# A change to a kernel

A Trainium2 kernel in raw Bass. Each change is traced through the code before it is run; then its result is given, and at the end why.

## The inputs

From the reference program:

~~~python
kernel_name = 'mk_recurrent_d1_jaxref_r4_c70a21'
~~~

The reference program's inputs, by name, type and shape:

~~~text
L0_attn_x: float32 [4, 1024, 256]
L0_attn_W_q: float32 [256, 256]
L0_attn_W_k: float32 [256, 256]
L0_attn_W_v: float32 [256, 256]
L0_attn_W_o: float32 [256, 256]
L0_ffn_wqkv: float32 [2, 256, 1536]
L0_ffn_q_scale: float32 [2, 64]
L0_ffn_k_scale: float32 [2, 64]
L0_ffn_wo: float32 [2, 512, 256]
L0_ffn_ln_g: float32 [2, 256]
L0_ffn_ln_b: float32 [2, 256]
L0_ffn_w1: float32 [2, 256, 1364]
L0_ffn_b1: float32 [2, 1364]
L0_ffn_w2: float32 [2, 682, 256]
L0_ffn_b2: float32 [2, 256]
~~~

## The kernel

This version passes the check below. Parts that the changes do not touch are left out, as marked.

~~~python
import numpy as np
import concourse.bass as bass
from concourse import mybir
from contextlib import ExitStack
F32 = mybir.dt.float32
F32R = mybir.dt.float32r
BF16 = mybir.dt.bfloat16
ALU = mybir.AluOpType
ACT = mybir.ActivationFunctionType
AX = mybir.AxisListType
P = 128
D = 256
KD = D // P
BATCH, SEQ = 4, 1024
TOK = BATCH * SEQ
TILES = TOK // P
TPB = SEQ // P
SUP = 4
SUPERS = TILES // SUP
ST_ROWS = BATCH * (SEQ + 1)
CH, CD = 16, 16
GH = 4
CG = CH // GH
CS = CD ** -0.5
VW = 32
PAIRS = [(0, 0), (0, 1), (0, 2), (1, 0), (1, 1), (2, 0)]
SHIFT_ROW = len(PAIRS) * CD
SROWS = SHIFT_ROW + 2
SLOTS = 3
LOADS = 2 * len(PAIRS) + 1
LAYERS = 2
LH, LD = 8, 64
INNER = LH * LD
KI = INNER // P
HID = 682
HC = 6
QK_SCALE = 8.0
NEG = -1e30
WHOLE = HID // P
# ... lines 40 to 42 left out
ONE = 1
# ... lines 44 to 52 left out
    qs, ks, vin, _, _ = K.stacks
# ... lines 54 to 61 left out
        sb = lambda n, s, d: c.enter_context(nc.sbuf_tensor(n, s, d))
        ps = lambda n, s, d: c.enter_context(nc.psum_tensor(n, s, d))
        mine = []
        def sem(name):
            mine.append(c.enter_context(nc.semaphore(name)))
            return mine[-1]
        wst = sb("p1_wst", [P, KD, 768], F32)
        whi = sb("p1_whi", [P, KD, 768], F32R)
        wlo = sb("p1_wlo", [P, KD, 768], F32R)
# ... lines 71 to 76 left out
        thi = sb("p1_thi", [P, 2, KD, SUP * P], F32R)
        tlo = sb("p1_tlo", [P, 2, KD, SUP * P], F32R)
# ... lines 79 to 81 left out
        pT = ps("p1_pT", [P, KD, 512], F32)
        pQ = ps("p1_pQ", [P, 4, 512], F32)
        pV = ps("p1_pV", [P, 2, 2, D], F32)
        w_loaded, w_hi, w_split, masked = sem("p1_w_loaded"), sem("p1_w_hi"), sem("p1_w_split"), sem("p1_masked")
        x_loaded = [sem(f"p1_x_loaded{i}") for i in range(2)]
# ... lines 87 to 90 left out
        t_ready, t_hi, t_lo = sem("p1_t_ready"), sem("p1_t_hi"), sem("p1_t_lo")
# ... lines 92 to 98 left out
        block = c.enter_context(nc.Block())
        def steps(e, first, step):
            first()
            with e.Fori(0, SUPERS // 2 - 1) as it:
                for j in range(2):
                    step(it * 2 + j, j, it, False)
            step(SUPERS - 2, 0, SUPERS // 2 - 1, False)
            step(SUPERS - 1, 1, SUPERS // 2 - 1, True)
# ... lines 107 to 132 left out
            def step(s, j, it, final):
                store_xn(s, j, it)
                if not final and not (isinstance(s, int) and s >= SUPERS - 2):
                    sp.dma_start(xin[:, j], x_t[s + 2]).then_inc(x_loaded[j], 16)
                rest_of(s, j, it)
# ... lines 138 to 153 left out
            def step(s, j, it, final):
                if not final:
                    rstd_of(s + 1, 1 - j)
                for g in range(CG):
                    pool.wait_ge(part1, ONE + s * CG + g + 1)
                    pool.tensor_tensor(parts[:, g, 2], rest[:, g], parts[:, g, 1],
                                       ALU.subtract).then_inc(part2, 1)
# ... lines 161 to 177 left out
        def _(act):
            act.wait_ge(w_loaded, ONE + 32)
            act.activation(whi[:, :, :], wst[:, :, :], ACT.Copy).then_inc(w_hi, 1)
            def hi_of(s, j):
                act.wait_ge(t_ready, ONE + s + 1)
                act.activation(thi[:, j], pT[:, :, :], ACT.Copy).then_inc(t_hi, 1)
            def step(s, j, it, final):
                for g in range(CG):
                    u = s * CG + g
                    act.wait_ge(q_ready, ONE + u + 1)
                    act.wait_ge(part_stored[g], ONE + s * 16)
                    act.activation(parts[:, g, 0], pQ[:, g], ACT.Copy).then_inc(part0, 1)
                    act.wait_ge(rest_ready, ONE + CG + u + 1)
                    act.activation(parts[:, g, 1], rest[:, g], ACT.Copy).then_inc(part1, 1)
                    if g == CG - 2 and not final:
                        hi_of(s + 1, 1 - j)
            steps(act, lambda: hi_of(0, 0), step)
# ... lines 195 to 214 left out
            def lo_of(s, j):
                dve.wait_ge(t_hi, ONE + s + 1)
                dve.tensor_tensor(tlo[:, j], pT[:, :, :], thi[:, j].bitcast(F32), ALU.subtract).then_inc(t_lo, 1)
# ... lines 218 to 318 left out
        sb = lambda n, s, d: c.enter_context(nc.sbuf_tensor(n, s, d))
        ps = lambda n, s, d: c.enter_context(nc.psum_tensor(n, s, d))
        mine = []
        def sem(name):
            mine.append(c.enter_context(nc.semaphore(name)))
            return mine[-1]
# ... lines 325 to 337 left out
        pO = ps("ca_pO", [P, 512], F32)
# ... lines 339 to 347 left out
        block = c.enter_context(nc.Block())
# ... lines 349 to 374 left out
            def step(n, u, it, started, more):
                for i, k in enumerate(DIAGONAL):
                    if i == SPREAD_AT and more:
                        spread(u + 1, it)
                    for pair in range(2):
                        p = pr[:, k % 2, pair, :, 0:P]
                        pool.wait_ge(p_ready, ONE + 2 + n * 2 * NSTEP + 2 * k + pair + 1)
                        pool.sem_inc(K.passed, 1)
                        pool.affine_select(out=p, in_=p, compare_op=ALU.is_ge, fill=0.0, base=0,
                                           pattern=[[0, 2], [1, P]], channel_multiplier=-1).then_inc(cut, 1)
# ... lines 385 to 403 left out
            def step(n, u, it, started, more):
                at, _ = plan(started, more)
                if n and n - 1 + SLOTS < ITERS:
                    sp.wait_ge(s_ready, ONE + n * 2 * NSTEP)
                    load(n - 1 + SLOTS, (u - 1) % SLOTS)
                for job, kind, half in sum(at, []):
                    if kind == "out":
                        store(n - half, half, n * RJ + job + 1)
                    elif kind == "shift":
                        place_shift((u + 1) % SLOTS, n * RJ + job + 1)
# ... lines 414 to 511 left out
            def step(n, u, it, started, more):
                for k in range(NSTEP):
                    q0, w = span(k)
                    for pair in range(2):
                        act.wait_ge(s_ready, ONE + n * 2 * NSTEP + 2 * k + pair + 1)
                        act.wait_ge(pv_done, ONE + n * NSTEP + max(k - 1, 0))
                        act.activation(pr[:, k % 2, pair, :, 0:w], pS[:, pair, :, 0:w], ACT.Exp,
                                       scale=CS).then_inc(p_ready, 1)
                    if k == 0 and started:
                        copy_out(n - 1, 1)
                    if k == TPB // 2:
                        copy_out(n, 0)
# ... lines 524 to 591 left out
def load_h(sp, F, layer, X, s, j):
    r0 = (2 * layer + 1) * ST_ROWS + s * SUP * P + s * SUP // TPB + 1
    for cols, first in ((slice(0, P), r0), (slice(P, D), r0 - 1)):
        sp.dma_start(F.hh[:, j, :, cols], X[bass.ds(first, SUP * P), cols].rearrange("(n p) d -> p n d", p=P))\
          .then_inc(F.sems["h_loaded"][j], 16)
def score_place(h):
    return 2 * (h // 4) + h % 2, h // 2 % 2
def phase_window(nc, K, W, F, layer, X, wqkv, wo, qk_scales, w1):
    NW = TILES
# ... lines 601 to 603 left out
    base, masks = K.base, K.masks
    S = W.sems
    g0 = layer * NW
    def steps(e, step):
        with e.Fori(0, NW // 4 - 1) as it:
            for j in range(4):
                step(it * 4 + j, j, it)
        for j in range(4):
            step(NW - 4 + j, j, NW // 4 - 1)
# ... lines 613 to 621 left out
    with nc.Block() as block:
# ... lines 623 to 653 left out
            def step(w, j, it):
                if isinstance(w, int) and w == NW - 4:
                    start_feed()
                sp.wait_ge(S["x1_ready"], ONE + 2 + g0 + w + 1)
                sp.dma_start(X[bass.ds(stage_row(2 * layer + 1, w), P), :], x1[:, j % 2])\
                  .then_inc(S["x1_stored"][j % 2], 16)
                nxt = ahead(w, j, it, 4)
                if nxt:
                    load(*nxt)
# ... lines 663 to 667 left out
        def _(pool):
# ... lines 669 to 679 left out
            def add(w, j, it):
# ... lines 681 to 701 left out
            def step(w, j, it):
                nxt = ahead(w, j, it, 2)
                if nxt:
                    pool.wait_ge(S["pn_ready"], ONE + 2 * (g0 + w) + 2)
                rope(nxt)
            steps(pool, step)
        @block.scalar
        def _(act):
            act.dma_start(scales[:, :, :], qk_scales[layer][None].broadcast_to([P, 4, LD])).then_inc(S["w_loaded"], 16)
            act.dma_start(wo_st[:, :, :], wo[layer].rearrange("(k p) n -> p k n", p=P)).then_inc(S["w_loaded"], 16)
            def turned(w, j, it):
# ... lines 713 to 721 left out
            def exps(w, j, it, hf):
                act.wait_ge(S["max_ready"], ONE + 2 * (g0 + w) + hf + 1)
                for h in range(4 * hf, 4 * hf + 4):
                    bank, slot = score_place(h)
# ... lines 726 to 790 left out
        def _(dve):
            def split(i, lo, st, hi):
                dve.wait_ge(S["w_hi"], ONE + 4 * layer + i + 1)
                dve.tensor_tensor(lo, st, hi.bitcast(F32), ALU.subtract).then_inc(S["w_split"], 1)
            def lo_of(w, j, it):
                dve.wait_ge(S["t_hi"], ONE + g0 + w + 1)
                dve.tensor_tensor(tlo[:, j % 2], pX[:, 3, 0:D].rearrange("p (k t) -> p k t", k=KD),
                                  thi[:, j % 2].bitcast(F32), ALU.subtract).then_inc(S["t_lo"], 1)
# ... lines 799 to 884 left out
        def _(pe):
# ... lines 886 to 891 left out
            def project(w, j, it):
                pe.wait_ge(S["t_lo"], ONE + g0 + w + 1)
                for z in range(3):
# ... lines 895 to 908 left out
                    terms = [(t, m, k) for k in range(KD) for t, m in ((thi, qkv_hi), (thi, qkv_lo), (tlo, qkv_hi))]
# ... lines 910 to 933 left out
            def attend(w, j, it):
                last = min(w + 3, NW) if isinstance(w, int) else w + 3
# ... lines 936 to 955 left out
            def turn_k(w, j, it):
                last = min(w + 2, NW) if isinstance(w, int) else w + 2
# ... lines 958 to 963 left out
            def turn_q(w, j, it):
                last = min(w + 2, NW) if isinstance(w, int) else w + 2
# ... lines 966 to 969 left out
            def output(w, j, it):
                pe.wait_ge(S["ot_hi"], ONE + g0 + w + 1)
                terms = [(oth, m, k) for k in range(KI) for m in (wo_hi, wo_lo)] + [(otl, wo_hi, k) for k in range(KI)]
# ... lines 973 to 978 left out
            def score(w, j, it, hf):
# ... lines 980 to 984 left out
                for c in (2 * hf, 2 * hf + 1):
                    for r in range(2):
                        rows = slice(r * LD, (r + 1) * LD)
                        bank, slot = score_place(2 * c + r)
# ... lines 989 to 1001 left out
            pe.wait_ge(S["w_split"], ONE + 4 * layer + 4)
            pe.sem_inc(K.passed, 1)
            def step(w, j, it):
                a1, a2, a3 = (ahead(w, j, it, n) for n in (1, 2, 3))
                if a2:
                    project(*a2)
                attend(w, j, it)
                if a3:
                    turn_h(*a3)
                if a1:
                    score(*a1, 0)
# ... lines 1013 to 1019 stand in the diff
    (w2_st, w2_hi, w2_lo, b1a, b1g, lng, lnb, b2t, hh, xr, stt, mv, ve, rstd, hn, hf, thi, tlo, gl, af,
     ahi, alo, xb, x2, pT, pH, pO) = F.tensors
# ... lines 1022 to 1037 stand in the diff
        half = slice(3 * P * part, (3, WHOLE)[part] * P)
        return w[:, :, 0:TAIL_COL].rearrange("p k (z c) -> p k z c", z=2)[:, :, :, half]
    with nc.Block() as block:
        @block.sync
        def _(sp):
            def load(dst, src, columns=False, sem="w_loaded"):
                sp.dma_start(dst, src, allow_slow_non_contiguous=columns).then_inc(S[sem], 16)
            def row(stage, s):
                return stage * ST_ROWS + s * N + s * SUP // TPB + 1
            load(lng[:, :], ln_g[layer].rearrange("(k p) -> p k", p=P), True, sem="ln_loaded")
            load(lnb[:, :], ln_b[layer].rearrange("(k p) -> p k", p=P), True, sem="ln_loaded")
# ... lines 1049 to 1059 left out
            def load_x(s, j):
                sp.dma_start(xr[:, j], X[bass.ds(row(2 * layer + 1, s), N), :].rearrange("(n p) d -> p n d", p=P))\
                  .then_inc(S["x_loaded"][j], 16)
            def store(s, j):
                sp.wait_ge(S["x2_ready"], ONE + 2 + SUP * (g0 + s + 1))
                sp.dma_start(X[bass.ds(row(2 * layer + 2, s), N), :].rearrange("(n p) d -> p n d", p=P), x2[:, j])\
                  .then_inc(S["x2_stored"][j], 16)
            load_x(0, 0)
# ... lines 1068 to 1073 stand in the diff
                    load_h(sp, F, layer, X, s + 2, j)
                store(s - 1, 1 - j)
                if within(s, 1) is not None:
                    sp.wait_ge(S["xb_ready"], ONE + g0 + s)
                    load_x(s + 1, 1 - j)
            steps(sp, step)
            for j in range(2):
                sp.wait_ge(S["x2_stored"][j], ONE + (layer + 1) * (NS // 2) * 16)
            sp.sem_inc(K.passed, 1)
        @block.gpsimd
        def _(pool):
# ... lines 1085 to 1096 left out
            def low(s, j, ch):
                u = (g0 + s) * HC + ch
                pool.wait_ge(S["a_hi"], ONE + u + 1)
                pool.tensor_tensor(alo[:, j, ch], af[:, ch % 2], ahi[:, j, ch].bitcast(F32), ALU.subtract)\
                    .then_inc(S["a_lo"], 1)
            rstd_of(0, 0)
            rstd_of(1, 1)
            def body(s, j, it):
                for ch in range(WHOLE):
                    low(s, j, ch)
                    if ch == 1 and within(s, 2) is not None:
                        rstd_of(s + 2, j)
            body(0, 0, 0)
# ... lines 1110 to 1119 stand in the diff
            for part in range(3):
                act.activation(chunks_of(w1_hi, part), chunks_of(w1_st, part), ACT.Copy).then_inc(S["w_hi"], 1)
            def turned(s, j):
                act.wait_ge(S["t_ready"], ONE + g0 + s + 1)
                act.wait_ge(S["t_lo"], ONE + g0 + s)
                for k in range(KD):
                    ins = act.activation(hf[:, k], pT[:, k], ACT.Identity, bias=lnb[:, k:k + 1], scale=lng[:, k:k + 1])
                    ins.then_inc(S["hf_ready"], 1)
                act.wait_ge(S["hf_ready"], ONE + KD * (g0 + s + 1))
                act.activation(thi[:, j], hf[:, :, :], ACT.Copy).then_inc(S["t_hi"], 1)
            def gelus(s, j, midway=lambda: None):
                for ch in range(HC):
                    if ch == HC // 2:
                        midway()
                    u = (g0 + s) * HC + ch
                    act.wait_ge(S["g_ready"], ONE + u + 1)
                    act.wait_ge(S["act_ready"], ONE + u + 1)
                    rows = slice(0, P) if ch < WHOLE else slice(GATE_ROW, GATE_ROW + TAIL)
                    act.activation(gl[rows, ch % 2], pH[rows, ch % 2, 1], ACT.Gelu, bias=b1g[rows, ch:ch + 1])\
# ... lines 1139 to 1144 stand in the diff
            act.activation(w2_hi[:, :, :], w2_st[:, :, :], ACT.Copy).then_inc(S["w_hi"], 1)
            gelus(0, 0, lambda: turned(1, 1))
            def step(s, j, it):
                if within(s, 1) is not None:
# ... lines 1149 to 1155 stand in the diff
                dve.wait_ge(S["h_loaded"][j], ONE + (layer * (NS // 2) + it + 1) * 32)
                for n in range(SUP):
                    dve.bn_stats(stt[:, j, n], hh[:, j, n]).then_inc(S["stats"], 1)
                dve.wait_ge(S["stats"], ONE + (g0 + s) * SUP + SUP)
                dve.sem_inc(K.passed, 1)
# ... lines 1161 to 1168 left out
            def lo_of(s, j):
                dve.wait_ge(S["t_hi"], ONE + g0 + s + 1)
                dve.tensor_tensor(tlo[:, j], hf[:, :, :], thi[:, j].bitcast(F32), ALU.subtract).then_inc(S["t_lo"], 1)
            def gated(s, j, ch):
# ... lines 1173 to 1175 left out
                if ch < WHOLE:
                    dve.scalar_tensor_tensor(af[:, ch % 2], pH[:, ch % 2, 0], b1a[:, ch:ch + 1], gl[:, ch % 2],
                                             ALU.add, ALU.mult).then_inc(S["act_ready"], 1)
                else:
                    rows = slice(GATE_ROW, GATE_ROW + TAIL)
                    for row0 in (0, GATE_ROW):
                        ins = dve.scalar_tensor_tensor(af[row0:row0 + TAIL, ch % 2], pH[0:TAIL, ch % 2, 1],
                                                       b1a[rows, ch:ch + 1], gl[rows, ch % 2], ALU.add, ALU.mult)
                    ins.then_inc(S["act_ready"], 1)
            def tail_low(s, j):
                u = (g0 + s) * HC + WHOLE
                rows = slice(GATE_ROW, GATE_ROW + TAIL)
# ... lines 1188 to 1201 stand in the diff
                    if within(s, 2) is not None:
                        if ch == 2:
# ... lines 1204 to 1209 stand in the diff
                dve.wait_ge(S["w_hi"], ONE + 4 * layer + part + 1)
                dve.tensor_tensor(chunks_of(w1_lo, part), chunks_of(w1_st, part), chunks_of(w1_hi, part).bitcast(F32),
                                  ALU.subtract).then_inc(S["w_split"], 1)
# ... lines 1213 to 1218 left out
            dve.wait_ge(S["w_hi"], ONE + 4 * layer + 4)
            dve.tensor_tensor(w2_lo[:, :, :], w2_st[:, :, :], w2_hi[:, :, :].bitcast(F32), ALU.subtract)\
               .then_inc(S["w_split"], 1)
# ... lines 1222 to 1228 left out
            tail_low(0, 0)
            def step(s, j, it):
                if within(s, 1) is not None:
# ... lines 1232 to 1237 stand in the diff
        def _(pe):
# ... lines 1239 to 1244 stand in the diff
                ins.then_inc(S["t_ready"], 1)
            def up(s, j, midway=lambda: None):
                pe.wait_ge(S["t_lo"], ONE + g0 + s + 1)
                for ch in range(HC):
# ... lines 1249 to 1251 left out
                    pe.wait_ge(S["act_ready"], ONE + u + 1)
                    for half in range(2) if ch < WHOLE else (1,):
                        col = half * HA + ch * P if ch < WHOLE else TAIL_COL
                        cols = slice(col, col + P)
                        terms = [(m, t, k) for k in range(KD) for m, t in ((w1_hi, thi), (w1_hi, tlo), (w1_lo, thi))]
                        for i, (m, t, k) in enumerate(terms):
# ... lines 1258 to 1265 stand in the diff
                    ts = slice(n * P, (n + 1) * P)
                    terms = [(t, m, ch) for ch in range(WHOLE) for t, m in ((ahi, w2_hi), (ahi, w2_lo), (alo, w2_hi))]
                    terms += [(ahi, w2_hi, WHOLE), (ahi, w2_lo, WHOLE)]
                    for i, (t, m, ch) in enumerate(terms):
# ... lines 1270 to 1275 stand in the diff
                pe.wait_ge(S["w_split"], ONE + 4 * layer + 3)
                turn(1, 1)
            up(0, 0, midway)
            pe.wait_ge(S["w_split"], ONE + 4 * layer + 4)
            pe.sem_inc(K.passed, 1)
            def step(s, j, it):
# ... lines 1282 to 1420 stand in the diff
    sems.update({n: [c.enter_context(nc.semaphore(f"{prefix}{n}{i}")) for i in range(k)] for n, k in rings.items()})
    return sems
def start_at_one(e, sems):
    for s in sems:
        for x in (s if isinstance(s, list) else [s]):
            e.sem_inc(x, ONE)
# ... lines 1427 to 1434 stand in the diff
        sb("xt", [P, 4, D], F32), sb("hs", [P, 4, P], F32),
        sb("thi", [P, 2, KD, P], F32R), sb("tlo", [P, 2, KD, P], F32R),
        sb("qk", [P, 2, 2 * INNER], F32), sb("sq", [P, 2 * INNER], F32),
# ... lines 1438 to 1440 left out
        sb("v", [P, 4, INNER], F32), sb("kt", [P, KI, 2, P], F32), sb("qt", [P, KI, P], F32),
        sb("sm", [P, LH, 2 * P], F32), sb("nmax", [P, LH], F32), sb("sums", [P, LH], F32), sb("rsum", [P, LH], F32),
        sb("pe", [P, LH, 2 * P], F32), sb("pn", [P, LH, 2 * P], F32), sb("pt", [P, 4, 512], F32),
# ... lines 1444 to 1451 stand in the diff
        sb("b1a", [P, HC], F32), sb("b1g", [P, HC], F32), sb("lng", [P, KD], F32), sb("lnb", [P, KD], F32),
        sb("b2t", [P, D], F32), F.hh, sb("xr", [P, 2, SUP, D], F32),
        sb("stt", [P, 2, SUP, 6], F32), sb("mv", [P, 2, SUP, 2], F32), sb("ve", [P, 2, SUP], F32),
        sb("rstd", [P, 2, SUP], F32), sb("hn", [P, 2, SUP, D], F32), sb("hf", [P, KD, N], F32),
        sb("thi", [P, 2, KD, N], F32R), sb("tlo", [P, 2, KD, N], F32R), sb("gl", [P, 2, N], F32),
# ... lines 1457 to 1462 stand in the diff
        X = nc.dram_tensor("X", [(2 * LAYERS + 1) * ST_ROWS, D], F32, kind="Internal").ap()
        QKP = nc.dram_tensor("QKP", [BATCH * CG, P, 3, SEQ], BF16, kind="Internal").ap()
        VA = nc.dram_tensor("VA", [BATCH, CG, P, TPB, GH * CD], F32, kind="Internal").ap()
        AO = nc.dram_tensor("AO", [TOK, D], F32, kind="Internal").ap()
        K = Named()
        K.passed = c.enter_context(nc.semaphore("passed"))
        K.ident = sb("ident", [P, P], F32)
        K.identb = sb("identb", [P, P], BF16)
        K.mhalf = sb("mhalf", [P, 2 * LH], F32)
        K.zeros = sb("zeros", [(2 * LAYERS + 1) * BATCH, D], F32)
        K.masks = sb("masks", [P, 3, 2 * P], F32)
        K.base = sb("base", [P, TPB, 4, LD], F32)
        WS = semaphores(c, nc, "w_", (
# ... lines 1476 to 1478 left out
            "pt_first", "pt_last", "kt_ready", "kt_copied", "qt_ready", "qt_copied", "ot_ready", "ot_hi", "ot_lo",
            "tc_ready", "qkn_ready", "s_ready", "wo_ready"), {"qkv_loaded": 3, "x_loaded": 4, "x1_stored": 2})
        FS = semaphores(c, nc, "f_", (
# ... lines 1482 to 1488 stand in the diff
        K.zeroed = zeroed = c.enter_context(nc.semaphore("zeroed"))
        with nc.Block() as block:
            @block.gpsimd
            def _(pool):
                pool.memset(K.mhalf[:, :], -0.5)
                pool.memset(K.zeros[:, :], 0.0).then_inc(made, 1)
                pool.wait_ge(made, 1)
                pool.memset(K.ident[:, :], 0.0).then_inc(made, 1)
                pool.memset(K.identb[:, :], 0.0).then_inc(made, 1)
                pool.wait_ge(made, 3)
                for t in (K.ident, K.identb):
                    pool.affine_select(out=t[:, :], in_=t[:, :], compare_op=ALU.not_equal, fill=1.0,
                                       base=0, pattern=[[-1, P]], channel_multiplier=1).then_inc(made, 1)
            @block.sync
            def _(sp):
                sp.dma_start(K.base[:, :, :, :], tables).then_inc(zeroed, 16)
                sp.wait_ge(made, 1)
                sp.dma_start(X.rearrange("(g r) d -> g r d", r=SEQ + 1)[:, 0, :], K.zeros[:, :]).then_inc(zeroed, 16)
        with ExitStack() as c1:
            K.stacks = (c1.enter_context(nc.sbuf_tensor("ca_qs", [SROWS, SLOTS, GH, SEQ], BF16)),
                        c1.enter_context(nc.sbuf_tensor("ca_ks", [SROWS, SLOTS, GH, SEQ], BF16)),
                        c1.enter_context(nc.sbuf_tensor("ca_vin", [P, SLOTS, TPB, GH * CD], F32)),
                        c1.enter_context(nc.sbuf_tensor("ca_va", [P, SLOTS, TPB, GH * VW], F32)),
                        [c1.enter_context(nc.semaphore(f"ca_loaded{i}")) for i in range(SLOTS)])
            phase_project(nc, K, x, X, QKP, VA, wqk, wv)
            phase_causal(nc, K, QKP, VA, AO)
        with ExitStack() as c2:
            sb2 = lambda n, s, d: c2.enter_context(nc.sbuf_tensor(n, s, d))
# ... lines 1517 to 1532 stand in the diff
    inv = (f(1) / f(10000) ** (half / f(LD))).astype(f)
    t = np.arange(SEQ, dtype=f)
    freqs = t[:, None] * inv[None, :]
    base = ((half + f(0.4 * LD)) / f(1.4 * LD)).astype(f)
# ... lines 1537 to 1565 left out
~~~

## The check

Each version is built for the chip and then run in the instruction-level simulator with its race detector on. The run must end, and the outputs must be finite and agree with the reference within bounds. A version can fail by a data race, a semaphore race, a deadlock, NaN or inf, wrong values, a read of memory that it has not written, or a refusal by the build. The simulator fills memory that was never written with NaN and refuses most reads of bytes that still belong to an earlier tile. The race detector takes semaphore waits and drains, with what follows from them, as order. Queue order serves between TensorE's matmuls and transposes, except in the row-tile case below; on another engine it does not order a compute instruction's write after an earlier compute instruction's read, whatever the distance. It also counts as data races, when nothing orders them, two engines on one PSUM bank and 32-partition quadrant, reads included; two matmuls from different row tiles of one tiling mode into one bank and quadrant; and two Pool instructions in which different Q7 cores both read or both write the same 16 partitions, the cores being counted from each operand's start partition. A wait on an engine's compute instruction covers its earlier compute instructions. Most reads of SBUF or PSUM bytes last written under another tensor's name are refused, padding included.

## Change 1, to the kernel above

~~~diff
--- before.py
+++ after.py
@@ -1013,7 +1013,7 @@
                     score(*a1, 1)
                 output(w, j, it)
             steps(pe, step)
-def phase_feed(nc, K, W, F, layer, X, ln_g, ln_b, b1, w2, b2):
+def phase_feed(nc, K, W, F, layer, X, ln_g, ln_b, b1, w2, b2, AO, x, woc, out):
     NS = SUPERS
     N = SUP * P
     HA = WHOLE * P
@@ -1022,16 +1022,26 @@
     w1_st, w1_hi, w1_lo = W.weights
     S = F.sems
     g0 = layer * NS
+    closing = layer == LAYERS - 1
+    O = F.closing
+    L = NS - 1
+    a = [w1_st[:, j, 0:SUP * D].rearrange("p (n d) -> p n d", n=SUP) for j in range(2)]
+    by_tile = lambda t, n: t[:, n // 2, n % 2 * D:(n % 2 + 1) * D]
+    gate = [w1_st[:, :, SUP * D:SUP * D + N], gl]
+    spare = K.base[:, :, :, :].rearrange("p t f d -> p (t f d)").rearrange("p (z n d) -> p z n d", z=2, n=SUP)
+    xi = [spare[:, 0], hh[:, 1]]
+    prod = [spare[:, 1], af]
+    wo_st = w2_st[:, 0:KD]
+    res = [w2_st[:, KD:KD + SUP], xr[:, 0]]
+    last = lambda s: int(s == L)
+    a_hi = lambda s: [thi[:, 0, k] if s == L else alo[:, k, HC - 1] for k in range(KD)]
+    a_lo = lambda s: [tlo[:, 0, k] if s == L else O.lo[:, k] for k in range(KD)]
+    tiles = lambda d: d.rearrange("(s n p) d -> s p n d", n=SUP, p=P)
     def steps(e, step):
-        with e.Fori(0, NS // 2 - 2) as it:
-            step(it * 2 + 1, 1, it)
-            step(it * 2 + 2, 0, it + 1)
-        step(NS - 3, 1, NS // 2 - 2)
-        step(NS - 2, 0, NS // 2 - 1)
-        step(NS - 1, 1, NS // 2 - 1)
-        step(NS, 0, NS // 2)
+        for s in range(1, NS + 1):
+            step(s, s % 2, s // 2)
     def within(s, n):
-        return None if isinstance(s, int) and s + n >= NS else s + n
+        return None if s + n >= NS else s + n
     def chunks_of(w, part):
         if part == 2:
             return w[:, :, TAIL_COL:TAIL_COL + P]
@@ -1068,6 +1078,42 @@
             load_x(1, 1)
             sp.wait_ge(S["hn_ready"], ONE + g0 + 1)
             load_h(sp, F, layer, X, 2, 0)
+            def load_a(s):
+                sp.dma_start(a[s % 2], tiles(AO)[s]).then_inc(O.a_loaded[s % 2], 16)
+            def load_xi(s):
+                sp.dma_start(xi[last(s)], tiles(x)[s]).then_inc((O.xi_loaded, O.xi_last)[last(s)], 16)
+            def finished(s):
+                sp.wait_ge(O.res_ready, ONE + s + 1)
+                sp.dma_start(tiles(out)[s], res[0]).then_inc(O.stored, 16)
+                if s + 1 < L:
+                    load_xi(s + 1)
+            def closing_step(s, j, it):
+                if within(s, 2) is not None:
+                    sp.wait_ge(S["hn_ready"], ONE + g0 + s + 1)
+                    load_h(sp, F, layer, X, s + 2, j)
+                if within(s, 1) is not None:
+                    sp.wait_ge(S["xb_ready"], ONE + g0 + s)
+                    load_x(s + 1, 1 - j)
+                if s >= 3:
+                    finished(s - 3)
+                if s >= 2 and s < NS:
+                    sp.wait_ge(O.turned, ONE + s - 2 + 1)
+                    load_a(s)
+            if closing:
+                sp.wait_ge(S["w_split"], ONE + 4 * layer + 4)
+                sp.dma_start(wo_st, woc.rearrange("(k p) n -> p k n", p=P)).then_inc(O.wo_loaded, 16)
+                load_a(0)
+                load_a(1)
+                load_xi(0)
+                steps(sp, closing_step)
+                sp.wait_ge(S["hn_ready"], ONE + g0 + NS)
+                load_xi(L)
+                finished(L - 1)
+                for n in range(SUP):
+                    sp.wait_ge(O.res_ready, ONE + L + n + 1)
+                    sp.dma_start(tiles(out)[L][:, n], res[1][:, n]).then_inc(O.stored, 16)
+                sp.wait_ge(O.stored, ONE + (L + SUP) * 16)
+                return
             def step(s, j, it):
                 if within(s, 2) is not None:
                     sp.wait_ge(S["hn_ready"], ONE + g0 + s + 1)
@@ -1110,10 +1156,19 @@
             def step(s, j, it):
                 if within(s, 0) is not None:
                     body(s, j, it)
+            def gated_sum(s):
+                pool.wait_ge(O.xi_loaded, ONE + (s + 1) * 16)
+                pool.wait_ge(O.prod_ready, ONE + (s + 1) * SUP)
+                pool.wait_ge(O.stored, ONE + s * 16)
+                pool.tensor_tensor(res[0], prod[0], xi[0], ALU.add).then_inc(O.res_ready, 1)
             def whole(s, j, it):
                 add_b2(s - 1, 1 - j, it - 1 + j)
+                if closing and s >= 3:
+                    gated_sum(s - 3)
                 step(s, j, it)
             steps(pool, whole)
+            if closing:
+                gated_sum(L - 1)
         @block.scalar
         def _(act):
             act.wait_ge(S["w1_loaded"], ONE + (layer + 1) * 4 * 16)
@@ -1139,6 +1194,18 @@
                        .then_inc(S["gelu_done"], 1)
                     act.wait_ge(S["act_ready"], ONE + 2 + u + 1)
                     act.activation(ahi[:, j, ch], af[:, ch % 2], ACT.Copy).then_inc(S["a_hi"], 1)
+                    if closing and ch == HC // 2 and s >= 2:
+                        attended(s - 2)
+            def attended(s):
+                act.wait_ge(O.turned, ONE + s + 1)
+                for k in range(KD):
+                    ins = act.activation(a_hi(s)[k], pT[:, k], ACT.Copy)
+                ins.then_inc(O.hi, 1)
+            def silus(s):
+                act.wait_ge(S["x2_ready"], ONE + 2 + SUP * (g0 + s + 1))
+                act.wait_ge(O.prod_ready, ONE + s * SUP)
+                act.activation(gate[0], x2[:, s % 2].rearrange("p (k n) d -> p k (n d)", k=KD), ACT.Silu)\
+                   .then_inc(O.gate_ready, 1)
             act.wait_ge(S["ln_loaded"], ONE + (layer + 1) * 2 * 16)
             turned(0, 0)
             act.wait_ge(S["w_loaded"], ONE + (layer + 1) * 8 * 16)
@@ -1149,7 +1216,19 @@
                     turned(s + 1, 1 - j)
                 if within(s, 0) is not None:
                     gelus(s, j)
+                if closing and s == 1:
+                    act.wait_ge(O.wo_loaded, ONE + 16)
+                    act.activation(O.wo_hi[:, :, :], wo_st, ACT.Copy).then_inc(O.wo_split, 1)
+                if closing and s == NS:
+                    attended(s - 2)
+                    attended(L)
+                if closing and s >= 2:
+                    silus(s - 2)
             steps(act, step)
+            if closing:
+                for n in range(SUP):
+                    act.wait_ge(S["x2_ready"], ONE + 2 + SUP * (g0 + L) + n + 1)
+                    act.activation(by_tile(gate[1], n), x2[:, L % 2, n], ACT.Silu).then_inc(O.gate_ready, 1)
         @block.vector
         def _(dve):
             def moments(s, j, it):
@@ -1188,14 +1267,50 @@
                 dve.wait_ge(S["a_hi"], ONE + u + 1)
                 dve.tensor_tensor(ahi[rows, j, WHOLE], af[rows, WHOLE % 2], ahi[rows, j, WHOLE].bitcast(F32),
                                   ALU.subtract).then_inc(S["tail_lo"], 1)
+            def attended_lo(s):
+                dve.wait_ge(O.hi, ONE + s + 1)
+                for k in range(KD):
+                    ins = dve.tensor_tensor(a_lo(s)[k], pT[:, k], a_hi(s)[k].bitcast(F32), ALU.subtract)
+                ins.then_inc(O.lo_ready, 1)
+            def gated_output(s, n):
+                if n == 0:
+                    dve.wait_ge(O.gate_ready, ONE + s + 1)
+                    dve.wait_ge(O.res_ready, ONE + s)
+                dve.wait_ge(O.ao_ready, ONE + s * SUP + n + 1)
+                dve.tensor_tensor(prod[0][:, n], pO[:, n % 2, D:2 * D], by_tile(gate[0], n), ALU.mult)\
+                   .then_inc(O.prod_ready, 1)
+            def closing_tile(n):
+                dve.wait_ge(O.gate_ready, ONE + L + n + 1)
+                dve.wait_ge(O.ao_ready, ONE + L * SUP + n + 1)
+                dve.tensor_tensor(by_tile(prod[1], n), pH[:, n // 2, n % 2, 0:D], by_tile(gate[1], n), ALU.mult)\
+                   .then_inc(O.prod_ready, 1)
+                dve.wait_ge(O.prod_ready, ONE + L * SUP + n + 1)
+                if n == 0:
+                    dve.wait_ge(O.xi_last, ONE + 16)
+                    dve.wait_ge(O.res_ready, ONE + L)
+                dve.tensor_tensor(res[1][:, n], by_tile(prod[1], n), xi[1][:, n], ALU.add).then_inc(O.res_ready, 1)
             def residual(s, j, it):
                 dve.wait_ge(S["xb_ready"], ONE + g0 + s + 1)
-                dve.wait_ge(S["x2_stored"][j], ONE + (layer * (NS // 2) + it) * 16)
+                if closing:
+                    dve.wait_ge(O.gate_ready, ONE + max(s - 1, 0))
+                else:
+                    dve.wait_ge(S["x2_stored"][j], ONE + (layer * (NS // 2) + it) * 16)
                 for n in range(SUP):
                     if n == SUP - 1 and within(s, 1) is not None:
                         tail_low(s + 1, 1 - j)
+                    if closing and s == L and n == SUP - 1:
+                        gated_output(s - 1, n)
+                        closing_tile(0)
+                        closing_tile(1)
                     dve.wait_ge(S["o_ready"], ONE + (g0 + s) * SUP + n + 1)
+                    if closing and s >= 1 and (s < L or n < SUP - 1):
+                        dve.wait_ge(O.ao_ready, ONE + (s - 1) * SUP + n + 1)
                     dve.tensor_tensor(x2[:, j, n], pO[:, n % 2, 0:D], xb[:, j, n], ALU.add).then_inc(S["x2_ready"], 1)
+                    if closing and s >= 1 and (s < L or n < SUP - 1):
+                        gated_output(s - 1, n)
+                if closing and s == L:
+                    closing_tile(2)
+                    closing_tile(3)
             def body(s, j, it):
                 for ch in range(HC):
                     gated(s, j, ch)
@@ -1204,6 +1319,8 @@
                             moments(s + 2, j, it + 1)
                         elif ch == 3:
                             normalise(s + 2, j, it + 1)
+                    if closing and ch == WHOLE - 1 and s >= 2:
+                        attended_lo(s - 2)
             moments(0, 0, 0)
             normalise(0, 0, 0)
             for part in range(3):
@@ -1232,6 +1349,13 @@
                     lo_of(s + 1, 1 - j)
                 if within(s, 0) is not None:
                     body(s, j, it)
+                if closing and s == 1:
+                    dve.wait_ge(O.wo_split, ONE + 1)
+                    dve.tensor_tensor(O.wo_lo[:, :, :], wo_st, O.wo_hi[:, :, :].bitcast(F32), ALU.subtract)\
+                       .then_inc(O.wo_split, 1)
+                if closing and s == NS:
+                    attended_lo(s - 2)
+                    attended_lo(L)
                 residual(s - 1, 1 - j, it - 1 + j)
             steps(dve, step)
         @block.tensor
@@ -1239,6 +1363,8 @@
             def turn(s, j):
                 pe.wait_ge(S["hn_ready"], ONE + g0 + s + 1)
                 pe.wait_ge(S["hf_ready"], ONE + KD * (g0 + s))
+                if closing and s >= 4:
+                    pe.wait_ge(O.lo_ready, ONE + s - 3)
                 for k in range(KD):
                     for n in range(SUP):
                         ins = pe.transpose(pT[:, k, n * P:(n + 1) * P], hn[:, j, n, k * P:(k + 1) * P], K.ident[:, :])
@@ -1258,8 +1384,39 @@
                             ins = pe.matmul(pH[:, ch % 2, half], m[:, k, cols], t[:, j, k], start=i == 0,
                                             stop=i == len(terms) - 1)
                     ins.then_inc(S["g_ready"], 1)
+            def turn_a(s):
+                pe.wait_ge(O.a_loaded[s % 2], ONE + (s // 2 + 1) * 16)
+                pe.wait_ge(S["hf_ready"], ONE + KD * (g0 + min(s + 4, NS)))
+                pe.wait_ge(O.lo_ready, ONE + s)
+                for k in range(KD):
+                    for n in range(SUP):
+                        ins = pe.transpose(pT[:, k, n * P:(n + 1) * P], a[s % 2][:, n, k * P:(k + 1) * P], K.ident[:, :])
+                ins.then_inc(O.turned, 1)
+            def attend(s, n):
+                pe.wait_ge(O.lo_ready, ONE + s + 1)
+                if s == L:
+                    pe.wait_ge(S["act_ready"], ONE + 2 + (g0 + NS) * HC)
+                    bank = pH[:, n // 2, n % 2, 0:D]
+                else:
+                    pe.wait_ge(O.prod_ready, ONE + max(s * SUP + n - 1, 0))
+                    bank = pO[:, n % 2, D:2 * D]
+                ts = slice(n * P, (n + 1) * P)
+                hi, lo = a_hi(s), a_lo(s)
+                terms = [(t[k], m, k) for k in range(KD) for t, m in ((hi, O.wo_hi), (hi, O.wo_lo), (lo, O.wo_hi))]
+                for i, (t, m, k) in enumerate(terms):
+                    ins = pe.matmul(bank, t[:, ts], m[:, k], start=i == 0, stop=i == len(terms) - 1)
+                ins.then_inc(O.ao_ready, 1)
             def down(s, j):
                 for n in range(SUP):
+                    if closing and s == L and n == 1:
+                        turn_a(L)
+                    if closing and s == L and n == SUP - 1:
+                        attend(s - 1, n)
+                        for i in range(SUP):
+                            attend(L, i)
+                        pe.wait_ge(O.prod_ready, ONE + L * SUP)
+                    elif closing and s >= 1:
+                        pe.wait_ge(O.prod_ready, ONE + max((s - 1) * SUP + n - 1, 0))
                     pe.wait_ge(S["a_lo"], ONE + (g0 + s) * WHOLE + WHOLE)
                     pe.wait_ge(S["tail_lo"], ONE + g0 + s + 1)
                     pe.wait_ge(S["x2_ready"], ONE + (g0 + s) * SUP + n + 1)
@@ -1270,6 +1427,10 @@
                         ins = pe.matmul(pO[:, n % 2, 0:D], t[:, j, ch, ts], m[:, ch], start=i == 0,
                                         stop=i == len(terms) - 1)
                     ins.then_inc(S["o_ready"], 1)
+                    if closing and s == 1 and n == 0:
+                        pe.wait_ge(O.wo_split, ONE + 2)
+                    if closing and s >= 1 and (s < L or n < SUP - 1):
+                        attend(s - 1, n)
             turn(0, 0)
             pe.wait_ge(S["w_split"], ONE + 4 * layer + 1)
             def midway():
@@ -1282,139 +1443,10 @@
                 if within(s, 1) is not None:
                     turn(s + 1, 1 - j)
                 if within(s, 0) is not None:
-                    up(s, j)
+                    up(s, j, lambda: turn_a(s - 2) if closing and s >= 2 else None)
+                elif closing:
+                    turn_a(s - 2)
                 down(s - 1, 1 - j)
-            steps(pe, step)
-def phase_output(nc, K, AO, X, x, wo, out):
-    with ExitStack() as c:
-        sb = lambda n, s, d: c.enter_context(nc.sbuf_tensor(n, s, d))
-        ps = lambda n, s, d: c.enter_context(nc.psum_tensor(n, s, d))
-        mine = []
-        def sem(name):
-            mine.append(c.enter_context(nc.semaphore(name)))
-            return mine[-1]
-        wst = sb("p3_wst", [P, KD, D], F32)
-        whi = sb("p3_whi", [P, KD, D], F32R)
-        wlo = sb("p3_wlo", [P, KD, D], F32R)
-        a = sb("p3_a", [P, 2, SUP, D], F32)
-        f = sb("p3_f", [P, 2, SUP, D], F32)
-        xi = sb("p3_x", [P, 2, SUP, D], F32)
-        thi = sb("p3_thi", [P, 2, KD, SUP * P], F32R)
-        tlo = sb("p3_tlo", [P, 2, KD, SUP * P], F32R)
-        gate = sb("p3_gate", [P, 2, SUP, D], F32)
-        prod = sb("p3_prod", [P, 2, SUP, D], F32)
-        res = sb("p3_res", [P, 2, SUP, D], F32)
-        pT = ps("p3_pT", [P, KD, 512], F32)
-        pO = ps("p3_pO", [P, 2, 2, D], F32)
-        w_loaded, w_hi, w_split = sem("p3_w_loaded"), sem("p3_w_hi"), sem("p3_w_split")
-        a_loaded = [sem(f"p3_a_loaded{i}") for i in range(2)]
-        f_loaded = [sem(f"p3_f_loaded{i}") for i in range(2)]
-        x_loaded = [sem(f"p3_x_loaded{i}") for i in range(2)]
-        stored = [sem(f"p3_stored{i}") for i in range(2)]
-        t_ready, t_hi, t_lo = sem("p3_t_ready"), sem("p3_t_hi"), sem("p3_t_lo")
-        o_ready, prod_ready, gate_ready, res_ready = (
-            sem("p3_o_ready"), sem("p3_prod_ready"), sem("p3_gate_ready"), sem("p3_res_ready"))
-        tiles = lambda d: d.rearrange("(s n p) d -> s p n d", n=SUP, p=P)
-        block = c.enter_context(nc.Block())
-        def steps(e, step):
-            with e.Fori(0, SUPERS // 2 - 1) as it:
-                for j in range(2):
-                    step(it * 2 + j, j, it, True)
-            step(SUPERS - 2, 0, SUPERS // 2 - 1, True)
-            step(SUPERS - 1, 1, SUPERS // 2 - 1, False)
-        @block.sync
-        def _(sp):
-            def load_a(s, j):
-                sp.dma_start(a[:, j], tiles(AO)[s]).then_inc(a_loaded[j], 16)
-            def load_f(s, j):
-                r0 = 2 * LAYERS * ST_ROWS + s * SUP * P + s // 2 + 1
-                sp.dma_start(f[:, j], X[bass.ds(r0, SUP * P), :].rearrange("(n p) d -> p n d", p=P))\
-                  .then_inc(f_loaded[j], 16)
-            def load_x(s, j):
-                sp.dma_start(xi[:, j], tiles(x)[s]).then_inc(x_loaded[j], 16)
-            load_a(0, 0)
-            sp.dma_start(wst[:, :, :], wo.rearrange("(k p) n -> p k n", p=P)).then_inc(w_loaded, 16)
-            load_a(1, 1)
-            for s in range(2):
-                load_f(s, s)
-                load_x(s, s)
-            def step(s, j, it, more):
-                ahead = not (isinstance(s, int) and s + 2 >= SUPERS)
-                if ahead:
-                    sp.wait_ge(t_ready, ONE + s + 1)
-                    load_a(s + 2, j)
-                    sp.wait_ge(gate_ready, ONE + s + 1)
-                    load_f(s + 2, j)
-                sp.wait_ge(res_ready, ONE + s + 1)
-                sp.dma_start(tiles(out)[s], res[:, j]).then_inc(stored[j], 16)
-                if ahead:
-                    load_x(s + 2, j)
-            steps(sp, step)
-            for j in range(2):
-                sp.wait_ge(stored[j], ONE + 16 * SUPERS // 2)
-        @block.scalar
-        def _(act):
-            act.wait_ge(w_loaded, ONE + 16)
-            act.activation(whi[:, :, :], wst[:, :, :], ACT.Copy).then_inc(w_hi, 1)
-            def hi_of(s, j):
-                act.wait_ge(t_ready, ONE + s + 1)
-                act.activation(thi[:, j], pT[:, :, :], ACT.Copy).then_inc(t_hi, 1)
-            hi_of(0, 0)
-            def step(s, j, it, more):
-                if more:
-                    hi_of(s + 1, 1 - j)
-                act.wait_ge(f_loaded[j], ONE + (it + 1) * 16)
-                act.wait_ge(prod_ready, ONE + 2 * s)
-                act.activation(gate[:, j], f[:, j], ACT.Silu).then_inc(gate_ready, 1)
-            steps(act, step)
-        @block.vector
-        def _(dve):
-            start_at_one(dve, mine)
-            dve.wait_ge(w_hi, ONE + 1)
-            dve.tensor_tensor(wlo[:, :, :], wst[:, :, :], whi[:, :, :].bitcast(F32), ALU.subtract).then_inc(w_split, 1)
-            def lo_of(s, j):
-                dve.wait_ge(t_hi, ONE + s + 1)
-                dve.tensor_tensor(tlo[:, j], pT[:, :, :], thi[:, j].bitcast(F32), ALU.subtract).then_inc(t_lo, 1)
-            lo_of(0, 0)
-            dve.sem_inc(prod_ready, 2)
-            def step(s, j, it, more):
-                if more:
-                    lo_of(s + 1, 1 - j)
-                dve.wait_ge(gate_ready, ONE + s + 1)
-                for v in range(2):
-                    dve.wait_ge(o_ready, ONE + 2 * s + v + 1)
-                    dve.tensor_tensor(prod[:, j, 2 * v:2 * v + 2], pO[:, v], gate[:, j, 2 * v:2 * v + 2],
-                                      ALU.mult).then_inc(prod_ready, 1)
-                dve.wait_ge(prod_ready, ONE + 2 + 2 * s + 2)
-                dve.wait_ge(stored[j], ONE + it * 16)
-                dve.wait_ge(x_loaded[j], ONE + (it + 1) * 16)
-                dve.tensor_tensor(res[:, j], prod[:, j], xi[:, j], ALU.add).then_inc(res_ready, 1)
-            steps(dve, step)
-        @block.tensor
-        def _(pe):
-            def turn(s, j, it):
-                pe.wait_ge(a_loaded[j], ONE + (it + 1) * 16)
-                pe.wait_ge(t_lo, ONE + s)
-                for k in range(KD):
-                    for n in range(SUP):
-                        ins = pe.transpose(pT[:, k, n * P:(n + 1) * P], a[:, j, n, k * P:(k + 1) * P], K.ident[:, :])
-                ins.then_inc(t_ready, 1)
-            turn(0, 0, 0)
-            pe.wait_ge(w_split, ONE + 1)
-            def step(s, j, it, more):
-                pe.wait_ge(t_lo, ONE + s + 1)
-                for n in range(SUP):
-                    v, o = n // 2, n % 2
-                    if n == 1 and more:
-                        turn(s + 1, 1 - j, it + j)
-                    if o == 0:
-                        pe.wait_ge(prod_ready, ONE + 2 * s + v + 1)
-                    ts = slice(n * P, (n + 1) * P)
-                    terms = [(t, w, k) for k in range(KD) for t, w in ((thi, whi), (thi, wlo), (tlo, whi))]
-                    for i, (t, w, k) in enumerate(terms):
-                        ins = pe.matmul(pO[:, v, o], t[:, j, k, ts], w[:, k], start=i == 0, stop=i == len(terms) - 1)
-                    if o == 1:
-                        ins.then_inc(o_ready, 1)
             steps(pe, step)
 def semaphores(c, nc, prefix, names, rings):
     sems = {n: c.enter_context(nc.semaphore(prefix + n)) for n in names}
@@ -1427,8 +1459,8 @@
 class Named:
     pass
 def window_tensors(nc, c, W):
-    sb = lambda n, s, d: c.enter_context(nc.sbuf_tensor("w_" + n, s, d))
-    ps = lambda n, s, d: c.enter_context(nc.psum_tensor("w_" + n, s, d))
+    sb = lambda n, s, d: c.enter_context(nc.sbuf_tensor(W.name + n, s, d))
+    ps = lambda n, s, d: c.enter_context(nc.psum_tensor(W.name + n, s, d))
     W.tensors = (
         sb("wo_st", [P, KI, D], F32), sb("wo_hi", [P, KI, D], F32R), sb("wo_lo", [P, KI, D], F32R),
         sb("scales", [P, 4, LD], F32), sb("tab", [P, TPB, 4, LD], F32),
@@ -1444,8 +1476,8 @@
         sb("oth", [P, INNER], F32R), sb("otl", [P, INNER], F32R), sb("x1", [P, 2, D], F32),
         ps("pX", [P, 4, 512], F32), ps("pS", [P, 4, 2, 2 * P], F32))
 def feed_tensors(nc, c, F):
-    sb = lambda n, s, d: c.enter_context(nc.sbuf_tensor("f_" + n, s, d))
-    ps = lambda n, s, d: c.enter_context(nc.psum_tensor("f_" + n, s, d))
+    sb = lambda n, s, d: c.enter_context(nc.sbuf_tensor(F.name + n, s, d))
+    ps = lambda n, s, d: c.enter_context(nc.psum_tensor(F.name + n, s, d))
     N = SUP * P
     F.tensors = (
         sb("w2_st", [P, HC, D], F32), sb("w2_hi", [P, HC, D], F32R), sb("w2_lo", [P, HC, D], F32R),
@@ -1457,6 +1489,9 @@
         sb("af", [P, 2, N], F32), sb("ahi", [P, 2, HC, N], F32R), sb("alo", [P, 2, HC, N], F32R),
         sb("xb", [P, 2, SUP, D], F32), sb("x2", [P, 2, SUP, D], F32),
         ps("pT", [P, KD, N], F32), ps("pH", [P, 2, 2, N], F32), ps("pO", [P, 2, 512], F32))
+    O = F.closing
+    O.lo = sb("ao_lo", [P, KD, N], F32R)
+    O.wo_hi, O.wo_lo = sb("woc_hi", [P, KD, D], F32R), sb("woc_lo", [P, KD, D], F32R)
 def program(nc, x, wqk, wv, woc, wqkv, wo, qk_scales, ln_g, ln_b, w1, b1, w2, b2, tables, out):
     with ExitStack() as c:
         sb = lambda n, s, d: c.enter_context(nc.sbuf_tensor(n, s, d))
@@ -1482,7 +1517,15 @@
             "w_loaded", "w1_loaded", "ln_loaded", "w_hi", "w_split", "cleared", "x2_ready", "hn_ready", "xb_ready", "mv_ready", "ve_ready",
             "rstd_ready", "act_ready", "a_hi", "a_lo", "tail_lo", "t_ready", "t_hi", "t_lo", "hf_ready", "g_ready",
             "gelu_done", "stats", "o_ready"), {"h_loaded": 2, "x_loaded": 2, "x2_stored": 2})
+        OS = Named()
+        closing_sems = [c.enter_context(nc.semaphore("o_" + n)) for n in (
+            "xi_loaded", "wo_loaded", "wo_split", "turned", "hi", "lo_ready", "gate_ready", "prod_ready", "ao_ready",
+            "res_ready", "stored", "xi_last", "a_loaded0", "a_loaded1")]
+        (OS.xi_loaded, OS.wo_loaded, OS.wo_split, OS.turned, OS.hi, OS.lo_ready, OS.gate_ready, OS.prod_ready,
+         OS.ao_ready, OS.res_ready, OS.stored, OS.xi_last) = closing_sems[:-2]
+        OS.a_loaded = closing_sems[-2:]
         K.starts = [(x, ONE) for sems in (WS, FS) for v in sems.values() for x in (v if isinstance(v, list) else [v])]
+        K.starts += [(x, ONE) for x in closing_sems]
         K.starts += [(WS["kt_copied"], 1), (WS["exp_done"], 2), (WS["x1_ready"], 2), (WS["ot_lo"], 2),
                      (WS["qt_copied"], 1), (FS["act_ready"], 2), (FS["x2_ready"], 2)]
         made = c.enter_context(nc.semaphore("made"))
@@ -1517,16 +1560,16 @@
             weights = (sb2("big_st", [P, KD, 2 * HC * P], F32), sb2("big_hi", [P, KD, 2 * HC * P], F32R),
                        sb2("big_lo", [P, KD, 2 * HC * P], F32R))
             W, F = Named(), Named()
-            W.weights, W.sems, F.sems = weights, WS, FS
+            W.weights, W.sems, F.sems, F.closing = weights, WS, FS, OS
             F.hh = sb2("f_hh", [P, 2, SUP, D], F32)
-            with nc.Fori(0, LAYERS) as layer:
+            for layer in range(LAYERS):
+                W.name, F.name = ("w_", "wb_")[layer], ("f_", "fb_")[layer]
                 with ExitStack() as cw:
                     window_tensors(nc, cw, W)
                     phase_window(nc, K, W, F, layer, X, wqkv, wo, qk_scales, w1)
                 with ExitStack() as cf:
                     feed_tensors(nc, cf, F)
-                    phase_feed(nc, K, W, F, layer, X, ln_g, ln_b, b1, w2, b2)
-        phase_output(nc, K, AO, X, x, woc, out)
+                    phase_feed(nc, K, W, F, layer, X, ln_g, ln_b, b1, w2, b2, AO, x, woc, out)
 def rotary_tables():
     f = np.float32
     half = np.arange(0, LD, 2, dtype=f)
~~~

### Trace

1. The diff, hunk by hunk.
   - `phase_feed` gains AO, x, woc, out. Its `steps` is unrolled to s = 1..8, and new views sit over `w1_st`, `w2_st`, `K.base`, `hh`, `xr`, `gl`, `af`, `alo`, `thi`, `tlo`.
   - sync: `closing_step`, loads of AO, x and woc, and stores to out. In layer 1 it returns before the old step.
   - Pool: `gated_sum`. Scalar: `attended`, `silus`, the woc high part, and final silus into `gl`.
   - Vector: `attended_lo`, `gated_output`, `closing_tile`, and new waits in `residual`.
   - Tensor: `turn_a`, `attend`, waits in `turn` and `down`. `phase_output` goes.
   - Names `wb_`/`fb_`, three new tensors, 14 semaphores added to `K.starts`, and the layer loop in Python.

2. Unrolling. The old calls were (it*2+1, 1, it) and (it*2+2, 0, it+1), ending (8, 0, 4). `step(s, s % 2, s // 2)` gives (1,1,0), (2,0,1), (7,1,3), (8,0,4), which match. `within(8, 0)` is None.

3. Space, bytes per partition. Big weights take 36864, `hh` 8192, and the K tensors 512+256+64+1024+3072+8192 = 13120. Feed before the change is 130432 plus `x2` 8192, which is 138624 with the new 4096+2048+2048 included. The sum is 196800 against about 212992, so it fits. PSUM is unchanged: pT 2, pH 4, pO 2 banks.

4. View shapes. `w1_st` is [P,2,1536]: `a` takes columns 0:1024 of each half, `gate[0]` takes 1024:1536, disjoint. `K.base` has 2048 floats, two [4,256] blocks. `w2_st` chunks 0:2 hold woc and 2:6 hold `res[0]`. `alo[:, k, HC - 1]` is chunk 5, while Pool's `low` writes only 0..4. These fit.

5. Are the weights dead when overwritten? Sync waits `w_split` at ONE+8. The fourth split of layer 1 follows every vector read, and each split waited for scalar's `w_hi`. That closes `a` and `wo_st`. `gate[0]` is first written after `x2_ready`, later still. `K.base` was last read in the window phase, a Block earlier. The lines between the w1 split and the w2 split are partly left out; the printed dependencies need only h 0..2 and x 0..1, all issued before this wait.

6. pT is shared between `turn` and `turn_a`. At step S, `turn(S+1)` comes first, then `turn_a(S-2)` inside `up(S)`.
   - `turn_a(0)` at S=2 waits `hf_ready` for KD*(g0+4), which is scalar's `turned(3)` at the start of its step 2. Low parts of h read `hf`, not pT.
   - `turn(4)` at S=3 waits `lo_ready` ONE+1, which is `attended_lo(0)` from vector step 2.
   - `turn_a(6)` at S=8 caps at KD*(g0+8). `turn_a(7)` waits `lo_ready` ONE+7, so vector has finished pT of 6.
   Vector reads pT only after `O.hi`, so two engines never read it together.

7. Overwriting the operands of `attend`. `attended(s)` writes alo chunk 5 after `O.turned` s+1. `turn_a(s)` is issued after `down(s)`, which held `attend(s-1, ·)`, and a wait covers earlier matmuls. Tile 7 breaks this order, since `turn_a(7)` sits inside `down(7)` while `attend(6)` is unfinished. It uses `thi[:, 0]` and `tlo[:, 0]` instead, last read by `up(6)`. Closed by `a_hi = lambda s: [thi[:, 0, k] if s == L ...`.

8. Can scalar or vector stall in mid body? Scalar runs `attended(s-2)` after chunk 3, and tensor must reach midway first. The line placing `midway()` in `up` is left out. The first use, `up(0, 0, midway)`, already feeds `turned(1, 1)` before scalar's chunk 3. Tensor's chunk 5 needs vector's chunk 3, so the placement has to be at chunk 4 or before. Vector's `attended_lo` comes after chunk 4, which scalar serves after `attended`. No cycle.

9. pO banks, middle trip s=3, n=2 (bank 0). `down` waits `x2_ready` for count 12+2-1 = 13 (offset 2), so x2(3,0) is done. It also waits `prod_ready` 8+1 = 9, so product (2,0) is done. Then `attend(2,2)` writes columns 256:512 of bank 0. Vector's x2(3,2) waits `ao_ready` 11, so tensor has left the bank before the read. The `start` of `attend` clears bits, not data, over the whole bank, as the Trainium skill's PSUM page says, and the first group is complete. It holds.

10. Last trip, s=7.
   - n=0: prod >= 23 and x2 count >= 27, both from vector step 7.
   - `attend(6,0)` needs `lo_ready` 7, given by `attended_lo(6)`.
   - n=1: `turn_a(7)`, then scalar `attended(7)` and vector `attended_lo(7)`; neither needs `residual(7)`, so their place ahead of it is safe.
   - n=2: prod >= 25 needs gate 7 and `res_ready` 6. `silus(6)` follows `attended(7)`, and `gated_sum(5)` is in Pool's step 8.
   - n=3: `attend(6,3)` waits prod 27-1 = 26, so bank 1 is free. Tile 7's attends go to the four pH banks after the full `act_ready`. Tensor then waits prod 28, which `gated_output(6,3)` gives before `closing_tile(0)`.
   - `closing_tile(0)` and `(1)` need x2(7,0) and (7,1), done already. Tiles 2 and 3 come after x2(7,3). No cycle.

11. Is the reuse in `closing_tile` ordered? `af` was read by Pool, scalar and vector. Tensor waited `a_lo` and `tail_lo` in `down(7,0)`, and vector waits `ao_ready` 29. `gl` is written after `x2_ready`, past every `gated` read. `xr[:, 0]` was last read by `add_b2(6)`, covered by `xb_ready` g0+8. `hh[:, 1]` is reloaded after `hn_ready` g0+8. The same-engine read after write waits `prod_ready` 28+n+1.

12. Recurrent buffers. x2[s%2] is rewritten after `gate_ready` s-1, i.e. `silus(s-2)`. gate[0] waits prod 4s. prod[0] waits `res_ready` s. res[0] waits `stored` 16s. xi[0] reloads after `res_ready`. `load_a(s)` waits turned s-1, after the transposes of s-2.

13. Semaphores. `res_ready` is raised by Pool seven times and then by vector, whose first raise follows its wait for 7. `wo_split` goes scalar, then vector, with a wait between. `stored` has one DMA in flight until the end, where only 11*16 is awaited; 7+4 = 11. `xi_loaded` gets 7 loads and the last has its own. a_loaded[0] and [1] get four each.

14. Sync progress. Step s waits `xb_ready` s, then `res_ready` s-2 from Pool's step s, which needs products of s-3 from vector step s-1. `load_h(s+2)` and `load_x(s+1)` precede that wait. In layer 1 nothing printed waits `x2_stored`; `residual` swaps it for `gate_ready`. The body of `add_b2` is left out.

15. Operands. Pool touches only SBUF. Each vector instruction has at most one PSUM input. fp32r operands are written by scalar, vector or Pool as fp32r. In `silus` the Silu input and output are both [P,2,512], and tile order matches the old `f`. In layer 1 each new view is filled before its first read, under the name its reader uses.

16. Weighing. No race, cycle or miscount was found. The riskiest access is tile 7's attention inside `down(7)`, closed by the separate `thi`/`tlo` slots, the pH banks behind `act_ready`, and `pe.wait_ge(O.prod_ready, ONE + L * SUP)`. The residue is in left-out lines. The forecast is a pass.

Verdict before the run: it passes the check (chance of passing: 82 in 100).

### Result

The version passed the check. It also gave the right result on a Trainium2 chip.

## Why change 1 passed

A near version failed with a semaphore race:

~~~text
SemaphoreRace: Pool (I-19300) waits for semaphore $179 o_xi_loaded >= 113, which can be met by SP (I-19113) (incremented it to 113) and also by SP (I-19115) (incremented it to 129): on hardware the wait may pass after either.
~~~

From that version to this one:

~~~diff
--- before.py
+++ after.py
@@ -1082,5 +1082,5 @@
                 sp.dma_start(a[s % 2], tiles(AO)[s]).then_inc(O.a_loaded[s % 2], 16)
             def load_xi(s):
-                sp.dma_start(xi[last(s)], tiles(x)[s]).then_inc(O.xi_loaded, 16)
+                sp.dma_start(xi[last(s)], tiles(x)[s]).then_inc((O.xi_loaded, O.xi_last)[last(s)], 16)
             def finished(s):
                 sp.wait_ge(O.res_ready, ONE + s + 1)
@@ -1287,5 +1287,5 @@
                 dve.wait_ge(O.prod_ready, ONE + L * SUP + n + 1)
                 if n == 0:
-                    dve.wait_ge(O.xi_loaded, ONE + NS * 16)
+                    dve.wait_ge(O.xi_last, ONE + 16)
                     dve.wait_ge(O.res_ready, ONE + L)
                 dve.tensor_tensor(res[1][:, n], by_tile(prod[1], n), xi[1][:, n], ALU.add).then_inc(O.res_ready, 1)
@@ -1521,7 +1521,7 @@
         closing_sems = [c.enter_context(nc.semaphore("o_" + n)) for n in (
             "xi_loaded", "wo_loaded", "wo_split", "turned", "hi", "lo_ready", "gate_ready", "prod_ready", "ao_ready",
-            "res_ready", "stored", "a_loaded0", "a_loaded1")]
+            "res_ready", "stored", "xi_last", "a_loaded0", "a_loaded1")]
         (OS.xi_loaded, OS.wo_loaded, OS.wo_split, OS.turned, OS.hi, OS.lo_ready, OS.gate_ready, OS.prod_ready,
-         OS.ao_ready, OS.res_ready, OS.stored) = closing_sems[:-2]
+         OS.ao_ready, OS.res_ready, OS.stored, OS.xi_last) = closing_sems[:-2]
         OS.a_loaded = closing_sems[-2:]
         K.starts = [(x, ONE) for sems in (WS, FS) for v in sems.values() for x in (v if isinstance(v, list) else [v])]
~~~

The easiest place to break is the count on `xi_loaded`. After `steps(sp, closing_step)`, whose last step issues `load_xi(6)`, sync waits only for `hn_ready` and issues `load_xi(L)` before `finished(L - 1)`. Nothing there waits for tile 6's load, so both DMAs can be in flight.

In the near version both raised `xi_loaded`. Pool's `gated_sum(6)` waits ONE + 7*16 = 113. The message says SP (I-19113) reaches 113 and SP (I-19115) reaches 129 = ONE + 8*16, and that either can meet the wait. A DMA's 16 increments come from engines that finish independently, the Trainium skill's DMA page says, so early ones of the later load can fill the count while part of `xi[0]` is stale. That harm on a chip was not run.

Here `(O.xi_loaded, O.xi_last)[last(s)]` gives the last load its own semaphore, and `closing_tile` waits `O.xi_last`. The seven loads left on `xi_loaded` are serial: each `load_xi(s + 1)` follows `sp.wait_ge(O.res_ready, ONE + s + 1)`, and Pool raises that only after waiting for load s. The rule is the skill page's: one semaphore per in-flight slot.

The trace in hindsight. The forecast was right. Step 13 came nearest: "`xi_loaded` gets 7 loads and the last has its own" is the deciding fact, but it is only counted, not tied to two loads in flight, and step 16 ranked another access as riskiest.

Step 3 is false in "130432 plus x2 8192": 130432 already holds `x2`; the 8192 added is 4096+2048+2048. The totals 138624 and 196800 stand.

Step 8's bound on the placement comes from the first use: scalar runs `turned(1, 1)` before its chunk 3, which vector's chunk 3 needs, so `turn(1, 1)` must come before tensor's wait for chunk 5. The new use alone does not need the bound, since vector's chunk 3 is done before scalar reaches `attended`. That step rested on left-out lines of `up`, and parts of 5 and 14 rested on other left-out lines. The pass settles their doubts about deadlock and load order.

To carry over. When a load is moved ahead of the wait that used to separate it from the previous load, check whether both can be in flight on one semaphore while a wait counts only the previous one; if so, give the early one its own semaphore, even when the final totals agree.
